# A change to a kernel

A Trainium2 kernel in raw Bass. Each change is traced through the code before it is run; then its result is given, and at the end why.

## The inputs

From the reference program:

~~~python
kernel_name = 'mk_hybrid_d2_jaxref_r8_c39de5'
~~~

The reference program's inputs, by name, type and shape:

~~~text
L0_attn_a_x: float32 [1, 2048, 128]
L0_attn_a_qkv_w: float32 [384, 128]
L0_attn_a_qkv_b: float32 [384]
L0_attn_a_out_w: float32 [128, 128]
L0_attn_a_out_b: float32 [128]
L0_attn_b_wq: float32 [128, 128]
L0_attn_b_bq: float32 [128]
L0_attn_b_wk: float32 [32, 128]
L0_attn_b_bk: float32 [32]
L0_attn_b_wv: float32 [32, 128]
L0_attn_b_bv: float32 [32]
L0_attn_b_wo: float32 [128, 128]
L0_attn_b_bo: float32 [128]
L0_ffn_Wq: float32 [128, 512]
L0_ffn_Wk: float32 [128, 512]
L0_ffn_Wv: float32 [128, 512]
L0_ffn_Wqa: float32 [128, 64]
L0_ffn_Wqb: float32 [64, 512]
L0_ffn_Wka: float32 [128, 64]
L0_ffn_Wkb: float32 [64, 512]
L0_ffn_Wg1a: float32 [128, 16]
L0_ffn_Wg1b: float32 [16, 512]
L0_ffn_bg1: float32 [512]
L0_ffn_Wg2a: float32 [128, 16]
L0_ffn_Wg2b: float32 [16, 512]
L0_ffn_bg2: float32 [512]
L0_ffn_We: float32 [128, 4]
L0_ffn_Wga: float32 [128, 64]
L0_ffn_Wgb: float32 [64, 512]
L0_ffn_norm_w: float32 [64]
L0_ffn_Wo: float32 [512, 128]
L1_attn_a_in_proj_w: float32 [128, 512]
L1_attn_a_conv_w: float32 [256, 1, 4]
L1_attn_a_conv_b: float32 [256]
L1_attn_a_x_proj_w: float32 [256, 40]
L1_attn_a_dt_proj_w: float32 [8, 256]
L1_attn_a_dt_proj_b: float32 [256]
L1_attn_a_A_log: float32 [256, 16]
L1_attn_a_Dparam: float32 [256]
L1_attn_a_out_proj_w: float32 [256, 128]
L1_attn_b_p20_decay_log: float32 [64]
L1_attn_b_p20_theta: float32 [64]
L1_attn_b_ctrl_W: float32 [128, 544]
L1_attn_b_ctrl_b: float32 [544]
L1_attn_b_p20c_W: float32 [128, 384]
L1_attn_b_qconv_w: float32 [128, 4]
L1_attn_b_kconv_w: float32 [128, 4]
L1_attn_b_vconv_w: float32 [128, 4]
L1_attn_b_mnorm_scale: float32 [8]
L1_attn_b_vnorm_scale: float32 [128]
L1_attn_b_ramp_logit: float32 [128]
L1_attn_b_out_W: float32 [256, 128]
L1_attn_b_out_b: float32 [128]
L1_ffn_gate_w: float32 [8, 128]
L1_ffn_gate_bias: float32 [8]
L1_ffn_w1: float32 [8, 128, 128]
L1_ffn_w3: float32 [8, 128, 128]
L1_ffn_w2: float32 [8, 128, 128]
L1_ffn_sw1: float32 [256, 128]
L1_ffn_sw3: float32 [256, 128]
L1_ffn_sw2: float32 [128, 256]
~~~

## The kernel

This version passes the check below. Parts that the changes do not touch are left out, as marked.

~~~python
import math
from contextlib import ExitStack
import concourse.bass as bass
from concourse import mybir
F32 = mybir.dt.float32
BF16 = mybir.dt.bfloat16
ALU = mybir.AluOpType
ACT = mybir.ActivationFunctionType
AX = mybir.AxisListType
N = 2048
D = 128
NT = N // 128
NB = N // 512
# ... lines 14 to 18 left out
    def inc(self):
        self.made += 1
        return self.sem, self.step
# ... lines 22 to 24 left out
    def wait_ge(self, signal, n):
        if n > 0 and self.past.get(signal, 0) < n:
            self.past[signal] = n
            if n > signal.given:
                self.engine.wait_ge(signal.sem, (n - signal.given) * signal.step)
class Context:
# ... lines 31 to 50 left out
    def keep_busy(self, bank, n):
        for _ in range(n):
            self.nc.tensor.matmul(bank, self.ident_bf[:, :], self.ident_bf[:, :].unsqueeze(1).broadcast_to([128, 4, 128]), start=True, stop=True)
# ... lines 54 to 69 left out
class LayerNorm:
    def __init__(self, g, mem, banks, x_in=(), pool_from=NB, first=0, ready=None, unread=None, space=None):
# ... lines 72 to 82 left out
        self.counted, self.deviations, self.turned, self.copied, self.scaled = self.signals
# ... lines 84 to 101 left out
    def apply(self, b):
        if b < self.first:
            return
        g = self.g
        on_pool = b >= self.pool_from
        queue, engine, scaled = (g.pool, g.nc.gpsimd, self.scaled_on_pool) if on_pool else (g.dve, g.nc.vector, self.scaled)
        queue.wait_ge(self.deviations, 2 * b + 2)
        for t in range(4 * b, 4 * b + 4):
            engine.tensor_scalar(self.xn[:, t, :], g.x_tok[:, t, :], self.mv[:, t, 0:1], self.rstd[:, t:t + 1], ALU.subtract, ALU.mult).then_inc(*scaled.inc())
    def deviation(self, b):
        if b < self.first:
            return
        g, r = self.g, self.rstd[:, 4 * b:4 * b + 4]
        g.act.wait_ge(self.counted, 2 * b + 2)
        g.nc.scalar.activation(r, self.mv[:, 4 * b:4 * b + 4, 1], ACT.Ln, bias=g.eps_ln[:, :]).then_inc(*self.deviations.inc())
        g.act.wait_ge(self.deviations, 2 * b + 1)
        g.nc.scalar.activation(r, r, ACT.Exp, scale=-0.5).then_inc(*self.deviations.inc())
    def turn(self, b):
        if b < self.first:
            return
        g = self.g
        for t in range(4 * b, 4 * b + 4):
            if b >= self.pool_from:
                g.pe.wait_ge(self.scaled_on_pool, t + 1 - 4 * self.pool_from)
            else:
                g.pe.wait_ge(self.scaled, t + 1)
            i = g.nc.tensor.transpose(self.banks[b][:, tile(t % 4)], self.xn[:, t, :], g.ident[:, :])
        i.then_inc(*self.turned.inc())
    def copy(self, b):
        if b < self.first:
            return
        g = self.g
        g.act.wait_ge(self.turned, b + 1)
        if self.unread:
            g.act.wait_ge(*self.unread(b))
        g.nc.scalar.copy(g.xnT[:, blk(b)], self.banks[b][:, :]).then_inc(*self.copied.inc())
def layer_norm_T(g, first=0):
    with ExitStack() as mem:
        norm = LayerNorm(g, mem, g.ps[0:NB], first=first)
        for b in range(NB):
            norm.statistics(b)
            if b > 0:
                norm.apply(b - 1)
            norm.deviation(b)
            if b > 0:
                norm.turn(b - 1)
                norm.copy(b - 1)
        norm.apply(NB - 1)
        norm.turn(NB - 1)
# ... lines 151 to 153 left out
class Ring:
    def __init__(self, banks, uses, readers, after=None):
        self.banks, self.uses, self.readers, self.after = banks, uses, readers, after
        self.at = {use: i for i, use in enumerate(uses)}
    def bank(self, u, t):
        return self.banks[self.at[u, t] % len(self.banks)]
    def read_out(self, i):
        u, t = self.uses[i]
        signal, per, first = self.readers[u]
        return signal, per * t + first
    def before(self, u, t):
# ... lines 165 to 167 left out
        return self.after.last(i + len(self.banks)) if self.after else (self.read_out(0)[0], 0)
    def last(self, k):
        return self.read_out(max(i for i in range(len(self.uses)) if i % len(self.banks) == k))
# ... lines 171 to 185 left out
def attention(g, w, weights_in, x_in=(), beside=None):
    nc, pe, dve, act, pool, sp = g.nc, g.pe, g.dve, g.act, g.pool, g.sp
    with ExitStack() as mem:
        norm = LayerNorm(g, mem, g.ps[4:8], x_in)
# ... lines 190 to 230 left out
        uses = []
        for n in steps:
            uses += [("exp", n, x) for x in range(2) if 0 <= n < UNITS_ALL]
            uses += [("turn", s, 0) for s in range(STAGES) if n == turn_at(s)]
        at = {use: i for i, use in enumerate(uses)}
        def bank(*use):
            return Eb[at[use] % 3]
        def bank_read(*use):
            i = at[use] - 3
            if i < 0:
                return (bias_made, 1) if i == -3 else (v_copied, NB)
            what, n, x = uses[i]
            return (exped, 2 * n + x + 1) if what == "exp" else (max_copied, n + 1)
# ... lines 244 to 250 left out
        def on_pe():
# ... lines 252 to 290 left out
            def scores(m, x):
                s, u = m // STAGE, m % STAGE
                p, t, b = s // NB, 4 * (s % NB) + u // NB, u % NB
                if p == 0:
                    pe.wait_ge(chosen_copied, b + 2)
                else:
                    pe.wait_ge(load_k[p % 2], 6 * ((p + 1) // 2))
                if p > 0:
                    pe.wait_ge(load_q[p % 2], 6 * ((p + 1) // 2))
                elif s > 0:
                    pe.wait_ge(chosen_copied, LATE_UNIT + s)
                pe.wait_ge(maxed, m - 1)
                nc.tensor.matmul(Mb[m % 2][:, blk(x)], Q[p % 2][half_of(x, ROWS), tile(t)], K[p % 2][half_of(x, ROWS), blk(b)], start=True, stop=True).then_inc(*scored.inc())
            def scores_T(n, x):
# ... lines 305 to 307 left out
                pe.wait_ge(*bank_read("exp", n, x))
                nc.tensor.matmul(bank("exp", n, x)[:, :], K[p % 2][half_of(x, ROWS + PARTS), tile(t)], Q[p % 2][half_of(x, ROWS + PARTS), blk(j)],
                                 start=True, stop=True).then_inc(*scored_T.inc())
            def turn_max(s):
                pe.wait_ge(max_split, 4 * (s + 1))
                pe.wait_ge(*bank_read("turn", s, 0))
                nc.tensor.matmul(bank("turn", s, 0)[0:8 * PARTS, 0:128], nparts[:, :, :, :].rearrange("p x r t -> p (x r t)"), g.ident_bf[:, :],
# ... lines 315 to 348 left out
            def project(j, c):
                if j == LAST:
                    pe.wait_ge(evacuated, STAGES)
                    g.keep_busy(PVb, (4, 6)[c])
# ... lines 353 to 357 left out
            g.keep_busy(PVb, 9)
            norm.turn(0)
            g.keep_busy(PVb, 3)
            norm.turn(1)
            project_unit(0)
            norm.turn(2)
            project_unit(1)
            norm.turn(3)
# ... lines 366 to 371 left out
            for n in steps:
# ... lines 373 to 375 left out
                if m < UNITS_ALL:
                    scores(m, 1)
                if 0 <= n < UNITS_ALL:
                    scores_T(n, 1)
                if m < UNITS_ALL:
                    scores(m, 0)
# ... lines 382 to 412 left out
        def on_dve():
# ... lines 414 to 426 left out
            norm.apply(0)
            norm.statistics(2)
            norm.apply(1)
            norm.statistics(3)
            norm.apply(2)
            split_rest(0)
            norm.apply(3)
# ... lines 434 to 481 left out
        def on_act():
# ... lines 483 to 513 left out
            norm.deviation(0)
            norm.deviation(1)
            norm.copy(0)
            norm.deviation(2)
            norm.copy(1)
            cut_high(0)
            norm.deviation(3)
# ... lines 521 to 540 left out
            def exponential(n, x):
                act.wait_ge(valued, 2 * ((n - RING) // 2 + 1))
                act.wait_ge(scored_T, 2 * n + x + 1)
                nc.scalar.activation(PT[:, n % RING, x, :], bank("exp", n, x)[:, :], ACT.Exp, scale=float(HD) ** -0.5).then_inc(*exped.inc())
            def copy_max(s):
# ... lines 546 to 548 left out
                nc.scalar.copy(nrows[:, :], bank("turn", s, 0)[0:8 * PARTS, 0:128]).then_inc(*max_copied.inc())
# ... lines 550 to 625 left out
        def on_sp():
# ... lines 627 to 637 left out
            def load_keys(loaded, p):
                for x in range(2):
                    h, r = 2 * p + x, 64 * x
                    for rows, parts in ((slice(r, r + 24), 3), (slice(r + 24, r + 40), 2), (slice(r + 40, r + 48), 1)):
                        nc.sync.dma_start(K[p % 2][rows, :], ks[0:parts, bass.ts(h, HD), :]).then_inc(*loaded.inc())
# ... lines 643 to 673 left out
        on_sp()
        on_pe()
        on_dve()
        on_act()
        g.rest(x_added)
        g.close(early, dmas, main, late, norm.signals, beside.signals if beside else ())
FH, DK = 8, 64
NEXP = 4
KD = FH * DK
ST = 1 + NEXP
# ... lines 684 to 693 stand in the diff
    with ExitStack() as mem:
        sb = lambda n, s, d=F32: mem.enter_context(nc.sbuf_tensor(f"{n}{g.uid()}", s, d))
        a1T, a2T = sb("low_rank_qk", [128, N]), sb("low_rank_gates", [128, N])
        ones_at, maskT = sb("bias_rows", [128, 1]), sb("expert_maskT", [NEXP, N])
        maskR = sb("expert_mask_rows", [128, N], BF16)
        selR = sb("expert_select", [128, NEXP, 128], BF16)
        head_ones = sb("head_ones", [128, 2, DK])
        mask, prob = sb("expert_mask", [128, NT, NEXP]), sb("expert_prob", [128, NT, NEXP])
        rw, rws, et = sb("expert_weight", [128, NT]), sb("expert_weight_scaled", [128, NT]), sb("expert_tmp", [128, NT])
        half, half_dense = sb("half_mask", [128, NT, NEXP, 8]), sb("half_dense", [128, 4, 8])
# ... lines 704 to 706 left out
        cum_s = sb("same_expert_cum", [128, NT, 128])
# ... lines 708 to 713 left out
        gk, ab = two("log_decay", [128, 2, KD]), sb("abs_logit", [128, 2, KD])
        eg, en = sb("exp_cum", [128, 2, KD]), sb("exp_neg_cum", [128, 2, KD])
# ... lines 716 to 727 left out
        Abank, Obank, Dbank = g.ps[3:5], g.ps[5:7], g.ps[7]
        logits = Dbank[:, 0:EARLY * NEXP].rearrange("p (t e) -> p t e", e=NEXP)
        turned_halves = Dbank[:, 256:512].rearrange("p (r s x) -> p r s x", r=4, x=8)[:, :, 8 - ST:8, :]
        norm = LayerNorm(g, mem, None, first=normed)
        zeroed, constants, masks_begun, rows_begun = s_zero = g.signals("states_zeroed constants masks_begun rows_begun")
        s_front = g.signals("low_made low_copied gates_low gates_copied logits_made routed logits_exped mask_turned mask_copied same_made same_masked rows_made")
        low_made, low_copied, gates_low, gates_copied, logits_made, routed, logits_exped, mask_turned, mask_copied, same_made, same_masked, rows_made = s_front
        s_gate = g.signals("gate_projected gate_exped gate_logged gate_sigmoid gate_made")
        gate_projected, gate_exped, gate_logged, gate_sigmoid, gate_made = s_gate
        s_gates = g.signals("gate_logits abs_made gate_exp gate_log gates_made cums_made exp_cums halves_made halves_exped halves_turned second_kept")
        gate_logits, abs_made, gate_exp, gate_log, gates_made, cums_made, exp_cums, halves_made, halves_exped, halves_turned, second_kept = s_gates
        s_keys = g.signals("v_made v_copied v_masked k_low k_steps k_exped k_made k_decayed q_low q_kept q_expert q_made q_dense")
        v_made, v_copied, v_masked, k_low, k_steps, k_exped, k_made, k_decayed, q_low, q_kept, q_expert, q_made, q_dense = s_keys
# ... lines 741 to 744 left out
        s_end = g.signals("squared gated sums_made sums_log rms_made normalised projected x_added")
        squared, gated, sums_made, sums_log, rms_made, normalised, projected, x_added = s_end
        readers = dict(g0=(gates_made, 2, 1), g1=(gates_made, 2, 2), v=(v_copied, 1, 1), klow=(k_steps, 7, 2), rs=(sums_log, 1, 1), gp=(gate_made, 1, 1),
                       cum0=(exp_cums, 2, 1), cum1=(exp_cums, 2, 2), rows=(halves_exped, 1, 1), out=(x_added, 1, 1), kvd=(state_added, 3, 0), k1=(k_decayed, 1, 1),
                       q2=(q_kept, 1, 1), tk1=(k1T, 1, 1), q1=(q_dense, 1, 1), tk0=(k0T, 1, 1), tq1=(q1T, 1, 1), tq0=(q0T, 1, 1),
                       turned=(norm.copied, 1, 1), low=(low_copied, 1, 1), glow=(gates_copied, 1, 1), mask=(mask_copied, 1, 1), same=(same_masked, 1, 1),
                       logit=(routed, 2, ROUTED_FIRST))
        uses = []
        for t in range(NT):
            tile_uses = [(u, t + USES_AHEAD.get(u, 1)) for u in TILE_USES if t + USES_AHEAD.get(u, 1) < NT]
# ... lines 755 to 762 stand in the diff
        ring = Ring(g.ps[0:3], uses, readers, entry)
        part = lambda u, t: entry if (u, t) in entry.at else ring
        bank, bank_read = lambda u, t: part(u, t).bank(u, t), lambda u, t: part(u, t).before(u, t)
        norm.banks = [bank("turned", b) for b in range(NB)]
        gate_bank = lambda t: entry.bank("gp", 0) if t == 0 else Dbank
        first_logits = lambda b: logits[:, 0:EARLY, :] if b == 0 else bank("logit", b)[:, 0:4 * NEXP].rearrange("p (t e) -> p t e", e=NEXP)
        unused = next(k for k in range(3) if ring.banks[k] is not bank("rs", NT - 1) and ring.banks[k] is not bank("out", NT - 1))
        def on_pool():
            nc.gpsimd.memset(ones_at[:, :], 0.0).then_inc(*constants.inc())
            pool.wait_ge(constants, 1)
# ... lines 773 to 833 left out
        def on_pe():
            def low_gates(b):
                pe.wait_ge(norm.copied, b + 1)
                pe.wait_ge(*bank_read("glow", b))
                nc.tensor.matmul(bank("glow", b)[0:113, :], w["Wa"][:, 128:241], g.xnT[:, blk(b)], start=True, stop=True).then_inc(*gates_low.inc())
            def low_rank(b):
                pe.wait_ge(*bank_read("low", b))
                nc.tensor.matmul(bank("low", b)[:, :], w["Wa"][:, 0:128], g.xnT[:, blk(b)], start=True, stop=True).then_inc(*low_made.inc())
            def route(b):
                if b > 0:
                    pe.wait_ge(*bank_read("logit", b))
# ... lines 845 to 847 left out
            def turn(b):
                pe.wait_ge(*bank_read("turned", b))
                norm.turn(b)
# ... lines 851 to 862 left out
            def gate_project(t):
                if t == 0:
                    pe.wait_ge(*entry.before("gp", 0))
                else:
                    pe.wait_ge(q_masked, t)
                pe.wait_ge(gates_copied, t // 4 + 1)
                for r in range(4):
                    i = nc.tensor.matmul(gate_bank(t)[:, tile(r)], w["Wc"][0:64, tile(r)], a2T[0:64, tile(t)], start=True, stop=True)
                i.then_inc(*gate_projected.inc())
            def gate_logit(t, k):
                u, r = f"g{k}", 64 + 32 * k
                pe.wait_ge(gates_copied, t // 4 + 1)
                pe.wait_ge(*bank_read(u, t))
                nc.tensor.matmul(bank(u, t)[:, :], a2T[r:r + 17, tile(t)], w["Wc"][r:r + 17, :], start=True, stop=True).then_inc(*gate_logits.inc())
            def values(t):
                pe.wait_ge(*bank_read("v", t))
                nc.tensor.matmul(bank("v", t)[:, :], g.xnT[:, tile(t)], w["Wp"][:, 1024:1536], start=True, stop=True).then_inc(*v_made.inc())
            def low_keys(t):
# ... lines 881 to 894 stand in the diff
                for r in range(2):
                    for k, lhs in ((0, half_dense[:, :, :]), (1, half[:, t, :, :])):
                        i = nc.tensor.matmul(bank("rows", t)[64 * r + 32 * k:64 * r + 32 * k + 32, 0:KD // 2], lhs.rearrange("p s x -> p (s x)"),
                                             every_other(gk[t % 2][:, k, :], r), start=True, stop=True)
                i.then_inc(*halves_made.inc())
            def turn_halves(t):
                pe.wait_ge(halves_exped, t + 1)
                pe.wait_ge(second_kept, t)
                pe.wait_ge(q_masked, t)
                pe.wait_ge(gate_made, t + 1 if t else 0)
                for c in range(2):
                    i = nc.tensor.transpose(Dbank[:, 256 + 128 * c:384 + 128 * c], eh_rows[:, tile(c)], g.ident[:, :])
                i.then_inc(*halves_turned.inc())
            def keys(t):
                pe.wait_ge(*bank_read("k1", t))
                nc.tensor.matmul(bank("k1", t)[:, :], g.xnT[:, tile(t)], w["Wp"][:, 512:1024], start=True, stop=True).then_inc(*k_made.inc())
            def low_queries(t):
                pe.wait_ge(*bank_read("q2", t))
                nc.tensor.matmul(bank("q2", t)[:, :], a1T[0:64, tile(t)], w["Wb"][0:64, :], start=True, stop=True).then_inc(*q_low.inc())
            def queries(t):
                pe.wait_ge(*bank_read("q1", t))
                nc.tensor.matmul(bank("q1", t)[:, :], g.xnT[:, tile(t)], w["Wp"][:, 0:512], start=True, stop=True).then_inc(*q_made.inc())
            def turn_heads(u, t, src, k):
                pe.wait_ge(*bank_read(u, t))
# ... lines 919 to 921 left out
            def turn_k1(t):
                pe.wait_ge(k_steps, 7 * t + 7)
                turn_heads("tk1", t, kg[t % 2], 1).then_inc(*k1_turned.inc())
# ... lines 925 to 927 left out
            def turn_q1(t):
                pe.wait_ge(q_expert, t + 1)
                turn_heads("tq1", t, qg, 1).then_inc(*q1_turned.inc())
            def turn_q0(t):
                pe.wait_ge(q_dense, t + 1)
                turn_heads("tq0", t, qg, 0).then_inc(*q0_turned.inc())
            def scores(t, k):
                q = t % 2
                pe.wait_ge((k0T, k1T)[k], t + 1)
                pe.wait_ge((q0T, q1T)[k], t + 1)
                for y in range(4):
                    for x in range(2):
                        if t == 0 and y == 0 and k == 0:
                            pe.wait_ge(*entry.last(3 + x))
                        if k == 0:
                            pe.wait_ge(state_added, 3 * (t - 1) + x + 1)
                        else:
                            pe.wait_ge(scores_masked, 4 * t + x + 1)
                        i = nc.tensor.matmul(Abank[x][:, tile(y)], kT[q][half_of(x), k, y, :], qT[q][half_of(x), k, y, :], start=True, stop=True)
                        if y == 3:
                            i.then_inc(*scored.inc())
            def spread_experts(t):
# ... lines 950 to 952 left out
                for e in range(NEXP):
                    i = nc.tensor.matmul(Dbank[:, tile(e)], selR[:, e, :], maskR[:, tile(t)], start=True, stop=True)
# ... lines 955 to 987 left out
            def update_dense(t):
                pe.wait_ge(*bank_read("kvd", t + 1))
# ... lines 990 to 992 left out
            def sum_squares(t):
                pe.wait_ge(squared, t + 1)
                pe.wait_ge(*bank_read("rs", t))
                nc.tensor.matmul(bank("rs", t)[:, :], head_ones[:, :, :].rearrange("p x e -> p (x e)"), flat(o_q), start=True, stop=True).then_inc(*sums_made.inc())
            def project(t):
                pe.wait_ge(normalised, t + 1)
                pe.wait_ge(*bank_read("out", t))
# ... lines 1000 to 1003 left out
            g.keep_busy(Dbank, 9)
            turn(0)
            g.keep_busy(Dbank, 2)
            low_gates(0)
            route(0)
            low_rank(0)
            gate_logit(0, 0)
            gate_logit(0, 1)
            low_keys(0)
            low_queries(0)
            turn_mask(entry, 0)
# ... lines 1015 to 1029 stand in the diff
            for t in range(NT):
# ... lines 1031 to 1041 stand in the diff
                    gate_project(t + 1)
                if t + 2 < NT:
                    gate_logit(t + 2, 0)
                    gate_logit(t + 2, 1)
                inter(t)
                if not after:
                    pe.wait_ge(*ring.last(unused))
                    g.keep_busy(ring.banks[unused], 15)
                intra(t)
                if after:
                    update(t, 0)
                    update(t, 1)
                    update_dense(t)
                    keys(t + 1)
                    queries(t + 1)
                if not after:
                    g.keep_busy(ring.banks[unused], 5)
                sum_squares(t)
                if not after:
                    g.keep_busy(ring.banks[unused], 8)
                if after:
                    turn_k0(t + 1)
                    turn_q0(t + 1)
# ... lines 1065 to 1073 stand in the diff
                if t in LATE_MASKS:
                    same_expert(ring, LATE_MASKS[t])
                if t == LATE_BLOCKS:
                    for b in range(1, NB):
                        low_gates(b)
                        low_rank(b)
                        route(b)
        def on_dve():
            def highest_logit(b):
                r, done = slice(4 * b, 4 * b + 4), 0 if b == 0 else ROUTED_FIRST + 2 * b - 2
# ... lines 1084 to 1112 left out
            def mask_same(r, b):
# ... lines 1114 to 1116 left out
                nc.vector.tensor_tensor(cum_s[:, 4 * b:4 * b + 4, :], same, four(g.cum[:, :]), ALU.mult)
                nc.vector.tensor_tensor(tri_s[:, 4 * b:4 * b + 4, :], same, four(g.tri[:, :]), ALU.mult).then_inc(*same_masked.inc())
            def weigh_gate(t):
                dve.wait_ge(gate_sigmoid, t + 1)
                dve.wait_ge(gated, t - 1)
                nc.vector.scalar_tensor_tensor(flat(gate[t % 2]), gate_bank(t)[:, :], w["norm"], sg[:, :], ALU.mult, ALU.mult).then_inc(*gate_made.inc())
            def finish_gates(t):
                for k in range(2):
                    dve.wait_ge(gate_log, t + 1)
                    dve.wait_ge(halves_made, t - 1)
                    nc.vector.scalar_tensor_tensor(gk[t % 2][:, k, :], bank(f"g{k}", t)[:, :], 0.0, ab[:, k, :], ALU.min, ALU.subtract).then_inc(*gates_made.inc())
# ... lines 1128 to 1135 left out
            def normalise_keys(t):
# ... lines 1137 to 1147 left out
                dve.wait_ge(exp_cums, 2 * t + 2)
                nc.vector.tensor_tensor(k[:, 1, :], k[:, 1, :], en[:, 1, :], ALU.mult).then_inc(*k_steps.inc())
            def decay_keys(t):
                dve.wait_ge(k_made, t + 1)
                dve.wait_ge(exp_cums, 2 * t + 1)
                dve.wait_ge(kv_dense, t - 1)
                nc.vector.tensor_tensor(kg[t % 2][:, 0, :], bank("k1", t)[:, :], en[:, 0, :], ALU.mult).then_inc(*k_decayed.inc())
            def expert_queries(t):
                dve.wait_ge(q_kept, t + 1)
                dve.wait_ge(exp_cums, 2 * t + 2)
                nc.vector.tensor_tensor(qg[:, 1, :], qg[:, 1, :], eg[:, 1, :], ALU.mult).then_inc(*q_expert.inc())
            def dense_queries(t):
                dve.wait_ge(q_made, t + 1)
                dve.wait_ge(q0_turned, t)
                nc.vector.scalar_tensor_tensor(qg[:, 0, :], bank("q1", t)[:, :], DK ** -0.5, eg[:, 0, :], ALU.mult, ALU.mult).then_inc(*q_dense.inc())
# ... lines 1163 to 1176 left out
            def mask_queries(t):
# ... lines 1178 to 1180 left out
                nc.vector.tensor_tensor(qm[:, :, :, :], qT[t % 2][:, 1, :, :].unsqueeze(1).broadcast_to([128, NEXP, 4, 128]),
                                        Dbank[:, :].rearrange("p (e t) -> p e t", e=NEXP).unsqueeze(2).broadcast_to([128, NEXP, 4, 128]), ALU.mult).then_inc(*q_masked.inc())
# ... lines 1183 to 1198 left out
            norm.statistics(0)
            norm.apply(0)
            norm.statistics(1)
            highest_logit(0)
            choose_experts(0, first)
            norm.statistics(2)
            subtract_max(0)
            finish_gates(0)
            mask_same(entry, 0)
            normalise_keys(0)
# ... lines 1209 to 1215 stand in the diff
            for t in range(NT):
# ... lines 1217 to 1228 stand in the diff
                    expert_queries(t + 1)
                if t + 2 < NT:
                    finish_gates(t + 2)
                if after:
                    add_state(t, 0)
                    add_state(t, 1)
                    add_state_dense(t)
# ... lines 1236 to 1242 stand in the diff
                if t == LATE_BLOCKS:
                    for b in range(1, NB):
                        highest_logit(b)
                    choose_experts(1, others)
                if t in LATE_MASKS:
                    mask_same(ring, LATE_MASKS[t])
        def on_act():
            def copy_low_gates(b):
                act.wait_ge(gates_low, b + 1)
                act.wait_ge(constants, 3)
# ... lines 1253 to 1256 left out
            def exp_logits(k, r):
                act.wait_ge(routed, 2 if k == 0 else ROUTED_FIRST + 6)
                nc.scalar.activation(prob[:, r, :], prob[:, r, :], ACT.Exp).then_inc(*logits_exped.inc())
# ... lines 1260 to 1262 left out
            def sigmoid(t):
                act.wait_ge(gate_projected, t + 1)
                act.wait_ge(gate_made, t)
                nc.scalar.activation(sg[:, :], gate_bank(t)[:, :], ACT.Exp, scale=-1.0).then_inc(*gate_exped.inc())
# ... lines 1267 to 1269 left out
                nc.scalar.activation(sg[:, :], sg[:, :], ACT.Exp, scale=-1.0).then_inc(*gate_sigmoid.inc())
            def gate_magnitude(t):
                for k in range(2):
                    act.wait_ge(gate_logits, 2 * t + k + 1)
                    act.wait_ge(gates_made, 2 * t)
                    nc.scalar.activation(ab[:, k, :], bank(f"g{k}", t)[:, :], ACT.Abs).then_inc(*abs_made.inc())
            def softplus(t):
                act.wait_ge(abs_made, 2 * t + 2)
                nc.scalar.activation(ab[:, :, :], ab[:, :, :], ACT.Exp, scale=-1.0).then_inc(*gate_exp.inc())
                act.wait_ge(gate_exp, t + 1)
                nc.scalar.activation(ab[:, :, :], ab[:, :, :], ACT.Ln, bias=1.0).then_inc(*gate_log.inc())
            def copy_values(t):
                act.wait_ge(v_made, t + 1)
                act.wait_ge(kv_dense, t - 1)
                nc.scalar.copy(v_t[t % 2][:, :, :].rearrange("p h e -> p (h e)"), bank("v", t)[:, :]).then_inc(*v_copied.inc())
            def keep_queries(t):
                act.wait_ge(q_low, t + 1)
                act.wait_ge(q1_turned, t)
                act.wait_ge(routed, 7 if t < EARLY else ROUTED)
                nc.scalar.activation(qg[:, 1, :], bank("q2", t)[:, :], ACT.Copy, scale=rws[:, t:t + 1]).then_inc(*q_kept.inc())
# ... lines 1290 to 1301 stand in the diff
                nc.scalar.activation(eh_rows[:, :], bank("rows", t)[:, 0:KD // 2], ACT.Exp, scale=1 / 16.0).then_inc(*halves_exped.inc())
            def copy_k1T(t):
                act.wait_ge(k1_turned, t + 1)
                nc.scalar.copy(kT[t % 2][:, 1, :, :].rearrange("p r t -> p (r t)"), bank("tk1", t)[:, :]).then_inc(*k1T.inc())
            def copy_q1T(t):
                act.wait_ge(q1_turned, t + 1)
                nc.scalar.copy(qT[t % 2][:, 1, :, :].rearrange("p r t -> p (r t)"), bank("tq1", t)[:, :]).then_inc(*q1T.inc())
            def copy_k0T(t):
                act.wait_ge(k0_turned, t + 1)
                nc.scalar.copy(kT[t % 2][:, 0, :, :].rearrange("p r t -> p (r t)"), bank("tk0", t)[:, :]).then_inc(*k0T.inc())
# ... lines 1312 to 1323 left out
            def rms(t):
                act.wait_ge(sums_made, t + 1)
                nc.scalar.activation(flat(o_q), bank("rs", t)[:, :], ACT.Ln, bias=g.eps_ln[:, :], scale=1.0 / DK).then_inc(*sums_log.inc())
                act.wait_ge(sums_log, t + 1)
                nc.scalar.activation(flat(o_q), flat(o_q), ACT.Exp, scale=-0.5).then_inc(*rms_made.inc())
            first, others = slice(0, EARLY), slice(EARLY, NT)
            norm.deviation(0)
            norm.copy(0)
            copy_low_gates(0)
            exp_logits(0, first)
            copy_low_rank(0)
            gate_magnitude(0)
            copy_mask(entry, 0)
            softplus(0)
# ... lines 1338 to 1361 stand in the diff
                    softplus(t + 2)
                if after:
                    sigmoid(t + 1)
                copy_out(t)
                square(t)
                rms(t)
                if after:
                    copy_k0T(t + 1)
# ... lines 1370 to 1378 stand in the diff
                        copy_low_rank(b)
                    exp_logits(1, others)
                if t in LATE_MASKS:
                    copy_mask(ring, LATE_MASKS[t])
        on_pool()
        on_pe()
        on_dve()
        on_act()
        g.rest(x_added)
        g.close(s_zero, norm.signals, s_front, s_gate, s_gates, s_keys, s_turn, s_out, s_end)
# ... lines 1389 to 1391 left out
def mamba(g, w, weights_in):
    nc, pe, dve, act, pool = g.nc, g.pe, g.dve, g.act, g.pool
    with ExitStack() as mem:
# ... lines 1395 to 1406 left out
        norm = LayerNorm(g, mem, g.ps[3:7])
# ... lines 1408 to 1421 left out
        uses = []
        for b in range(NB):
            uses += [(u, b + 1) for u in FRONT_USES if b + 1 < NB]
            uses += [("out", b - 1)] if b > 0 else []
            uses += [(u, b + 1) for u in ("p2", "p3") if b + 1 < NB]
            uses += [("v0", b + 2)] if b + 2 < NB else []
        ring = Ring(g.ps[7:8], uses + [("out", NB - 1)], readers, after=entry)
        part = lambda u, b: entry if (u, b) in entry.at else ring
        bank, before = lambda u, b: part(u, b).bank(u, b), lambda u, b: part(u, b).before(u, b)
# ... lines 1431 to 1487 left out
        def on_pe():
# ... lines 1489 to 1505 left out
            def rows(b):
# ... lines 1507 to 1551 left out
            g.keep_busy(Eb[0], 7)
# ... lines 1553 to 1555 left out
            norm.turn(0)
            convolve(0, 0, (3, 2, 1, 0))
            convolve(0, 1, (3, 2, 1, 0))
            norm.turn(1)
            norm.turn(2)
            norm.turn(3)
            rows(0)
# ... lines 1563 to 1571 left out
            for m in range(M):
# ... lines 1573 to 1576 left out
                if b + 1 < NB:
                    if n in (0, 1):
                        convolve(b + 1, 1, (3, 2) if n == 0 else (1, 0))
                    if n == 3:
                        rows(b + 1)
# ... lines 1582 to 1593 left out
        def on_dve():
# ... lines 1595 to 1662 left out
            norm.apply(0)
# ... lines 1664 to 1668 left out
            for b in range(1, NB):
                norm.apply(b)
# ... lines 1671 to 1688 left out
        def on_act():
# ... lines 1690 to 1722 left out
            def exponential(b):
                act.wait_ge(dt_read, 4 * b + 4)
                nc.scalar.activation(ee[:, :, :], ee[:, :, :], ACT.Exp, scale=-1.0).then_inc(*e_made.inc())
# ... lines 1726 to 1733 left out
            def decay(m):
# ... lines 1735 to 1737 left out
                for c in range(2):
                    act.wait_ge(scanned, 2 * m + c - 2)
                    nc.scalar.activation(decay_bank(m, c)[:, :], dt[:, c, unit_blk(m)], ACT.Exp, scale=negA[:, c, m % NS:m % NS + 1]).then_inc(*decay_made.inc())
# ... lines 1741 to 1747 left out
            for c in range(2):
                for q in range(CONV):
                    nc.scalar.activation(diagonal[:, c, q, :], g.ident[:, :], ACT.Copy, scale=w["conv_w"][:, c, q:q + 1]).then_inc(*diagonal_made.inc())
            nc.scalar.activation(negA[:, :, :], w["A_log"], ACT.Exp).then_inc(*A_exped.inc())
            norm.deviation(0)
            norm.deviation(1)
            norm.copy(0)
            norm.deviation(2)
            norm.deviation(3)
# ... lines 1757 to 1818 left out
def moe(g, w, weights_in, beside=None, store=None, normed=0, ahead=0):
    nc, pe, dve, act, pool = g.nc, g.pe, g.dve, g.act, g.pool
    with ExitStack() as mem:
# ... lines 1822 to 1831 left out
        norm = LayerNorm(g, mem, (g.ps[7], g.ps[6], g.ps[5], g.ps[7]), first=normed)
# ... lines 1833 to 1862 left out
        def on_pe():
# ... lines 1864 to 1895 left out
            if not normed:
                g.keep_busy(Bb[1], 14)
            norm.turn(0)
            norm.turn(1)
# ... lines 1900 to 1902 left out
            norm.turn(2)
# ... lines 1904 to 1907 left out
            norm.turn(3)
# ... lines 1909 to 1927 left out
            for r in range(len(shared), len(runs)):
# ... lines 1929 to 1931 left out
                if in_last(r, 4):
                    pe.wait_ge(following.copied, runs[r][1] - 4)
                    following.turn(runs[r][1] - 4)
            down_project(len(runs) - 1)
        def on_dve():
# ... lines 1937 to 1997 left out
            norm.apply(0)
            norm.apply(1)
            norm.statistics(2)
            norm.statistics(3)
            norm.apply(2)
            norm.apply(3)
# ... lines 2004 to 2024 left out
            for r in range(len(shared), len(runs)):
# ... lines 2026 to 2031 left out
                if in_last(r, 3):
                    following.apply(u - 3)
            add_x(len(runs) - 1)
        def on_act():
# ... lines 2036 to 2042 left out
            norm.deviation(0)
            norm.deviation(1)
            norm.copy(0)
            norm.deviation(2)
            norm.copy(1)
            norm.deviation(3)
# ... lines 2049 to 2054 left out
            nc.scalar.activation(sc[:, :, :], sc[:, :, :], ACT.Exp).then_inc(*logits_exped.inc())
            nc.scalar.preload_act_table(ACT.Silu)
            for r in range(1, len(runs)):
# ... lines 2058 to 2061 left out
                if ahead and r == routed_unit(NB - 1, 1):
                    nc.scalar.preload_act_table_set("natural_log_exp_and_others")
                    for b in range(ahead):
                        following.deviation(b)
# ... lines 2066 to 2089 left out
class RotationAngles:
# ... lines 2091 to 2096 left out
    def on_act(self):
# ... lines 2098 to 2105 left out
        nc.scalar.activation(cc(8), self.decay_log, ACT.Exp).then_inc(*self.decays.inc())
        act.wait_ge(self.decays, 1)
        nc.scalar.activation(cc(9), cc(8), ACT.Exp, scale=-1.0).then_inc(*self.decays.inc())
# ... lines 2109 to 2203 left out
def delta(g, w, tables, decay_start, made, weights_in):
    nc = g.nc
    with ExitStack() as mem:
# ... lines 2207 to 2209 left out
        q, k, bv = sb("queries", [128, N]), sb("keys", [128, N]), sb("beta_values", [128, N])
# ... lines 2211 to 2216 left out
        KN, KB, QB = [spread_out(flat[:, 0:N + N // HD], HD + 1)], [spread_out(flat[:, 2 * N:3 * N], HD)], [spread_out(pad[:, 0:N], HD)]
# ... lines 2218 to 2223 left out
        S = [sb(f"state{i}", [128, 2, SEG, HD + 1]) for i in range(2)]
# ... lines 2225 to 2256 left out
def delta_front(g, w, tables, r, weights_in, constants, swap, ones, npT, bd, selk, k, bv, dec, by_step, ramp, pad, KN, KB, QB):
    nc, pe, dve, act, pool = g.nc, g.pe, g.dve, g.act, g.pool
    with ExitStack() as mem:
# ... lines 2260 to 2269 left out
        dsts, squares, norm = (q, k, bv), (x2, x1), (pads[0], pads[1])
# ... lines 2271 to 2284 left out
        s_dve = g.signals("sine_made key_steps query_steps turned rested scanned unturned npd_made p20_added normed copied_on_dve cosine_turned keys_scaled values_scaled")
        sine_made, key_steps, query_steps, turned, rested, scanned, unturned, npd_made, p20_added, normed, copied_on_dve, cosine_turned, keys_scaled, values_scaled = s_dve
        CONSTANTS = 8 + HD
        rows = [(ap, home, i) for ap, home in ((keys_by_step, KB), (scaled_by_step, KN), (queries_by_step, QB)) for i in range(HD)]
# ... lines 2289 to 2292 left out
        row_home = lambda m: rows[m][1][:, :, :, rows[m][2]]
# ... lines 2294 to 2307 left out
        def on_pe():
            def turn(src, before, b):
                pe.wait_ge(sine_made, before + b + 1)
                nc.tensor.matmul(g.ps[b], swap[:, :], src[:, blk(b)], start=True, stop=True).then_inc(*swapped.inc())
# ... lines 2312 to 2339 left out
            def spread_row(m):
                source, _, i = rows[m]
# ... lines 2342 to 2355 left out
            for b in range(NORMED_AHEAD):
                turn(g.xnT, -NB, b)
            control(0, 0)
            ln.turn(NB - 1)
# ... lines 2360 to 2362 left out
            turn(g.xnT, -NB, NB - 1)
# ... lines 2364 to 2370 left out
            for b in range(NB):
                turn(inv, 0, b)
# ... lines 2373 to 2389 left out
        def on_dve():
# ... lines 2391 to 2403 left out
            ln.apply(NB - 1)
# ... lines 2405 to 2408 left out
            nc.vector.tensor_tensor(npT[:, :], npT[:, :], x2[:, :], ALU.add).then_inc(*turned.inc())
            dve.wait_ge(turned, 1)
# ... lines 2411 to 2464 left out
        def on_act():
# ... lines 2466 to 2470 left out
            def inverse_norm(n):
# ... lines 2472 to 2475 left out
                nc.scalar.activation(norm[i][:, blk(b)], norm[i][:, blk(b)], ACT.Exp, scale=-0.5).then_inc(*norms_exp.inc())
            ln.deviation(NB - 1)
# ... lines 2478 to 2497 left out
            for b in range(NB):
                act.wait_ge(sums_made, b + 1)
                nc.scalar.activation(CT[:, blk(b)], g.ps[b], ACT.Ln, bias=g.eps_rms[:, :], scale=1.0 / D).then_inc(*var_log.inc())
                act.wait_ge(var_log, b + 1)
                nc.scalar.activation(CT[:, blk(b)], CT[:, blk(b)], ACT.Exp, scale=-0.5).then_inc(*var_exp.inc())
# ... lines 2503 to 2515 left out
            for m in range(3 * HD):
                if not by_dve[m]:
                    if rows[m][0] is scaled_by_step:
# ... lines 2519 to 2529 left out
def delta_steps(g, w, selk, by_step, bv, dec, KN, KB, QB, S, ou, npT, ones, gt, base):
    nc, pe, dve, act, pool = g.nc, g.pe, g.dve, g.act, g.pool
    with ExitStack() as mem:
# ... lines 2533 to 2540 left out
        signals = g.signals("cleared start_made spread copied products predicted updates_made state_added decayed queried summed outs_copied base_made base_read gates_made gates_read")
        cleared, start_made, spread, copied, products, predicted, updates_made, state_added, decayed, queried, summed, outs_copied, base_made, base_read, gates_made, gates_read = signals
# ... lines 2543 to 2549 left out
        uses = []
        for s in range(STEPS):
            ahead = EACH * (s // GRP + 1) + SPREADS * (s % GRP)
            if s // GRP + 1 < GROUPS:
                uses += [("row", m) for m in range(ahead, min(ahead + SPREADS, EACH * (s // GRP + 2)))]
            if base_at(s) is not None:
                uses.append(("base", base_at(s)))
        at = {use: i for i, use in enumerate(uses)}
        bank = lambda *use: g.ps[at[use] % 4]
        def bank_read(*use):
            i = at[use] - 4
            if i < 0:
                return copied, 0
            kind, n = uses[i]
            return (copied, copies_of(n)) if kind == "row" else (base_read, n + 1)
# ... lines 2565 to 2580 left out
        def on_pe():
            def spread_row(m):
                grp, n = m // EACH, m % EACH
                cols = sources[n // HD][:, grp * GRP * SEG:(grp + 1) * GRP * SEG]
                pe.wait_ge(*bank_read("row", m))
# ... lines 2586 to 2595 left out
            def project_base(t):
                pe.wait_ge(*bank_read("base", t))
                nc.tensor.matmul(bank("base", t)[:, 0:128], npT[:, tile(t)], w["out"][:, 1, :], start=True, stop=False)
                nc.tensor.matmul(bank("base", t)[:, 0:128], ones[:, :], w["out_b"], start=False, stop=True).then_inc(*base_made.inc())
            def project_gate(t):
# ... lines 2601 to 2604 left out
                nc.tensor.matmul(o, ones[:, :], w["gate_b"], start=False, stop=True).then_inc(*gates_made.inc())
# ... lines 2606 to 2647 left out
        def on_act():
# ... lines 2649 to 2667 left out
            def make_gate(b):
                act.wait_ge(gates_made, 4 * b + 4)
# ... lines 2670 to 2691 left out
def delta_end(g, w, bd, q, gt, base, ramp, KB, QB, fin, S0, ou, spare, from_steps):
    nc, pe, dve, act, pool = g.nc, g.pe, g.dve, g.act, g.pool
    of_steps, outs_copied, base_read, gates_read = from_steps
    with ExitStack() as mem:
# ... lines 2696 to 2701 left out
        scale = float(HD) ** -0.5
# ... lines 2703 to 2706 left out
        def on_pool():
# ... lines 2708 to 2716 left out
            for b in range(NB - 1):
# ... lines 2718 to 2720 left out
                following.apply(b)
        def on_pe():
# ... lines 2723 to 2746 left out
            def finish(b, k):
# ... lines 2748 to 2751 left out
                if k == 6 and b > 0:
                    pe.wait_ge(summed, b)
                    following.turn(b - 1)
# ... lines 2755 to 2760 left out
            for b, k in late:
                if k in (3, 5):
                    g.keep_busy(g.ps[1], (11, 9)[k == 5])
                finish(b, k)
        def on_dve():
            nc.vector.tensor_scalar(ramp[:, :], w["mnorm"], scale, None, ALU.mult).then_inc(*scale_made.inc())
# ... lines 2767 to 2805 left out
        def on_act():
            for b in range(NB):
                act.wait_ge(summed, b + 1)
                nc.scalar.activation(t1[:, blk(b)], o_[:, blk(b)], ACT.Square, scale=scale).then_inc(*squared.inc())
                if b > 0:
                    following.deviation(b - 1)
                act.wait_ge(norms_made, b + 1)
                nc.scalar.activation(t2[:, blk(b)], g.ps[2], ACT.Ln, bias=g.eps_rms[:, :], scale=1.0 / HD).then_inc(*norms_log.inc())
                act.wait_ge(norms_log, b + 1)
                nc.scalar.activation(t2[:, blk(b)], t2[:, blk(b)], ACT.Exp, scale=-0.5).then_inc(*norms_exp.inc())
# ... lines 2816 to 2841 left out
def build(nc):
# ... lines 2843 to 2852 left out
    g.ident, g.tri, g.cum = keep("ident", [128, 128]), keep("tri", [128, 128]), keep("cum", [128, 128])
# ... lines 2854 to 2856 left out
    g.ones_row, rows = keep("ones_row", [1, 128]), keep("row_biases_sb", [128, 2 * D])
# ... lines 2858 to 2867 left out
    nc.gpsimd.memset(rows[:, :], 0.0).then_inc(*row_zeroed.inc())
    def load_mixer(name, k):
        a = src[name]
        nc.sync.dma_start(mixer_w[:, 0:a.shape[1]], a).then_inc(*mixer_in.inc())
        if k is not None:
            sp.wait_ge(row_zeroed, 1)
            nc.sync.dma_start(rows[0:1, :], row_src[k:k + 1, :]).then_inc(*mixer_in.inc())
# ... lines 2875 to 2898 left out
    nc.vector.tensor_scalar(g.cum[:, :], g.tri[:, :], g.half_col[:, 0:1], None, ALU.subtract).then_inc(*cum_made.inc())
    nc.vector.tensor_copy(g.ident_bf[:, :], g.ident[:, :]).then_inc(*cum_made.inc())
    nc.scalar.preload_act_table_set("natural_log_exp_and_others")
    row_1, row_2 = rows[0:1, 0:D], rows[0:1, D:2 * D]
# ... lines 2903 to 2914 left out
    with ExitStack() as mem:
# ... lines 2916 to 2923 left out
        delta(g, dict(views(mixer_w, DELTA_COLS), gate_b=rows[:, 0:D], out_b=rows[:, D:2 * D]), tables, rotation[:, 7:8], made, mixer_in)
    def store(b):
        rows = out[0].rearrange("(t p) d -> p t d", p=128)
        nc.sync.dma_start(rows[:, 4 * b:4 * b + 4, :], g.x_tok[:, 4 * b:4 * b + 4, :]).then_inc(*stored.inc())
# ... lines 2928 to 2930 left out
def kernel(**a):
# ... lines 2932 to 2937 left out
    rows = [b[256:384], a["L0_attn_a_out_b"]]
# ... lines 2939 to 2944 left out
    rows += [again(f("bv")), f("bo")]
# ... lines 2946 to 2970 left out
    rows += [b[416:544], f("out_b")]
    inputs = dict(x=a["L0_attn_a_x"][0], attn_a=attn_a, attn_b=attn_b, gla=gla, mamba=mamba_w, moe=moe_w, delta=delta_w,
                  row_biases=np.concatenate(rows).reshape(-1, 256))
# ... lines 2974 to 2978 left out
~~~

## The check

Each version is built for the chip and then run in the instruction-level simulator with its race detector on. The run must end, and the outputs must be finite and agree with the reference within bounds. A version can fail by a data race, a semaphore race, a deadlock, NaN or inf, wrong values, a read of memory that it has not written, or a refusal by the build. The simulator fills memory that was never written with NaN and refuses most reads of bytes that still belong to an earlier tile.

## Change 1, to the kernel above

~~~diff
--- before.py
+++ after.py
@@ -684,10 +684,10 @@
 EARLY, ROUTED_FIRST, ROUTED = 4, 13, 30
 TILE_USES = "cum0 cum1 v rows q2 klow g0 g1 kvd k1 q1 rs tk0 tq0 tk1 tq1 out".split()
 USES_AHEAD = dict(rs=0, out=0, g0=2, g1=2)
-LATE_TURNS, LATE_BLOCKS = 0, 1
+LATE_TURNS, LATE_BLOCKS = {0: (1,), 1: (2, 3)}, 1
 LATE_MASKS = {2: 1, 3: 2, 4: 3}
 ENTRY_USES = (("turned", 0), ("glow", 0), ("low", 0), ("g0", 0), ("g1", 0), ("klow", 0), ("q2", 0), ("mask", 0), ("v", 0), ("same", 0),
-              ("cum0", 0), ("cum1", 0), ("k1", 0), ("q1", 0), ("g0", 1), ("g1", 1), ("gp", 0), ("rows", 0), ("tk1", 0), ("tq1", 0),
+              ("cum0", 0), ("cum1", 0), ("k1", 0), ("q1", 0), ("rows", 0), ("g0", 1), ("g1", 1), ("tk1", 0), ("tq1", 0), ("gp", 0),
               ("tk0", 0), ("tq0", 0))
 def gla_ffn(g, w, weights_in, normed=0):
     nc, pe, dve, act, pool = g.nc, g.pe, g.dve, g.act, g.pool
@@ -755,8 +755,8 @@
             if t in LATE_MASKS:
                 tile_uses = tile_uses[:-1] + [("mask", LATE_MASKS[t]), tile_uses[-1], ("same", LATE_MASKS[t])]
             uses += tile_uses
-            if t == LATE_TURNS:
-                uses = uses[:-1] + [("turned", b) for b in range(1, NB)] + uses[-1:]
+            if t in LATE_TURNS:
+                uses = uses[:-1] + [("turned", b) for b in LATE_TURNS[t]] + uses[-1:]
             if t == LATE_BLOCKS:
                 uses += [(u, b) for b in range(1, NB) for u in ("glow", "low", "logit")]
         entry = Ring(g.ps[0:7], ENTRY_USES, readers)
@@ -881,14 +881,13 @@
                 pe.wait_ge(*bank_read("klow", t))
                 pe.wait_ge(low_copied, t // 4 + 1)
                 nc.tensor.matmul(bank("klow", t)[:, :], a1T[64:128, tile(t)], w["Wb"][64:128, :], start=True, stop=True).then_inc(*k_low.inc())
-            def cumulate(t):
-                for k, lhs in ((0, g.cum[:, :]), (1, cum_s[:, t, :])):
-                    u = f"cum{k}"
-                    pe.wait_ge(gates_made, 2 * t + k + 1)
-                    if k == 1:
-                        pe.wait_ge(same_masked, t // 4 + 1)
-                    pe.wait_ge(*bank_read(u, t))
-                    nc.tensor.matmul(bank(u, t)[:, :], lhs, gk[t % 2][:, k, :], start=True, stop=True).then_inc(*cums_made.inc())
+            def cumulate(t, k):
+                u = f"cum{k}"
+                pe.wait_ge(gates_made, 2 * t + k + 1)
+                if k == 1:
+                    pe.wait_ge(same_masked, t // 4 + 1)
+                pe.wait_ge(*bank_read(u, t))
+                nc.tensor.matmul(bank(u, t)[:, :], (g.cum[:, :], cum_s[:, t, :])[k], gk[t % 2][:, k, :], start=True, stop=True).then_inc(*cums_made.inc())
             def halves(t):
                 pe.wait_ge(*bank_read("rows", t))
                 pe.wait_ge(masks_begun, 3)
@@ -1015,15 +1014,15 @@
             values(0)
             same_expert(entry, 0)
             keys(0)
+            g.keep_busy(Dbank, 2)
+            cumulate(0, 0)
+            halves(0)
+            cumulate(0, 1)
+            queries(0)
             gate_logit(1, 0)
             gate_logit(1, 1)
-            queries(0)
-            cumulate(0)
-            halves(0)
-            g.keep_busy(Dbank, 6)
-            gate_project(0)
+            turn_k1(0)
             turn_halves(0)
-            turn_k1(0)
             turn_q1(0)
             turn_k0(0)
             turn_q0(0)
@@ -1031,11 +1030,16 @@
                 after = t + 1 < NT
                 scores(t, 0)
                 spread_experts(t)
+                if t == 0:
+                    gate_project(0)
+                    scores(0, 1)
                 if after:
-                    cumulate(t + 1)
+                    cumulate(t + 1, 0)
+                    cumulate(t + 1, 1)
                     values(t + 1)
                     halves(t + 1)
-                scores(t, 1)
+                if t > 0:
+                    scores(t, 1)
                 if after:
                     low_keys(t + 1)
                     low_queries(t + 1)
@@ -1065,9 +1069,8 @@
                     turn_halves(t + 1)
                     turn_k1(t + 1)
                     turn_q1(t + 1)
-                if t == LATE_TURNS:
-                    for b in range(1, NB):
-                        turn(b)
+                for b in LATE_TURNS[t] if t in LATE_TURNS else ():
+                    turn(b)
                 if t in LATE_MASKS:
                     turn_mask(ring, LATE_MASKS[t])
                 project(t)
@@ -1209,7 +1212,6 @@
             expert_queries(0)
             decay_keys(0)
             dense_queries(0)
-            finish_gates(1)
             dve.wait_ge(zeroed, 2)
             state_decay(0)
             norm.statistics(3)
@@ -1217,12 +1219,11 @@
                 after = t + 1 < NT
                 mask_scores(t, 0)
                 if t == 0:
-                    weigh_gate(0)
+                    finish_gates(1)
                 mask_queries(t)
                 mask_scores(t, 1)
-                if t == LATE_TURNS:
-                    for b in range(1, NB):
-                        norm.apply(b)
+                if t == 0:
+                    weigh_gate(0)
                 if after:
                     subtract_max(t + 1)
                     normalise_keys(t + 1)
@@ -1236,7 +1237,11 @@
                     decay_keys(t + 1)
                     dense_queries(t + 1)
                     weigh_gate(t + 1)
+                if t in (0, 1):
+                    norm.apply(2 * t + 1)
                 normalise(t)
+                if t == 0:
+                    norm.apply(2)
                 if after:
                     state_decay(t + 1)
                 add_x(t)
@@ -1290,12 +1295,11 @@
             def exp_keys(t):
                 act.wait_ge(k_steps, 7 * t + 2)
                 nc.scalar.activation(kg[t % 2][:, 1, :], kg[t % 2][:, 1, :], ACT.Exp).then_inc(*k_exped.inc())
-            def exp_cumulated(t):
-                for k in range(2):
-                    act.wait_ge(cums_made, 2 * t + k + 1)
-                    act.wait_ge(q_dense, t)
-                    nc.scalar.activation(eg[:, k, :], bank(f"cum{k}", t)[:, :], ACT.Exp, scale=1 / 16.0)
-                    nc.scalar.activation(en[:, k, :], bank(f"cum{k}", t)[:, :], ACT.Exp, scale=-1 / 16.0).then_inc(*exp_cums.inc())
+            def exp_cumulated(t, k):
+                act.wait_ge(cums_made, 2 * t + k + 1)
+                act.wait_ge(q_dense, t)
+                nc.scalar.activation(eg[:, k, :], bank(f"cum{k}", t)[:, :], ACT.Exp, scale=1 / 16.0)
+                nc.scalar.activation(en[:, k, :], bank(f"cum{k}", t)[:, :], ACT.Exp, scale=-1 / 16.0).then_inc(*exp_cums.inc())
             def exp_half(t):
                 act.wait_ge(halves_made, t + 1)
                 act.wait_ge(halves_turned, t)
@@ -1338,24 +1342,28 @@
             copy_values(0)
             keep_queries(0)
             exp_keys(0)
+            exp_cumulated(0, 0)
+            exp_half(0)
+            exp_cumulated(0, 1)
             gate_magnitude(1)
-            exp_cumulated(0)
-            softplus(1)
-            exp_half(0)
             copy_k1T(0)
             copy_q1T(0)
             copy_k0T(0)
             copy_q0T(0)
+            softplus(1)
             sigmoid(0)
-            for b in range(1, NB):
-                norm.deviation(b)
             for t in range(NT):
                 after = t + 1 < NT
                 if after:
-                    exp_cumulated(t + 1)
+                    exp_cumulated(t + 1, 0)
+                    exp_cumulated(t + 1, 1)
                     copy_values(t + 1)
                     exp_half(t + 1)
                     keep_queries(t + 1)
+                if t == 0:
+                    for b in range(1, NB):
+                        norm.deviation(b)
+                if after:
                     exp_keys(t + 1)
                 if t + 2 < NT:
                     gate_magnitude(t + 2)
@@ -1370,9 +1378,8 @@
                     copy_q0T(t + 1)
                     copy_k1T(t + 1)
                     copy_q1T(t + 1)
-                if t == LATE_TURNS:
-                    for b in range(1, NB):
-                        norm.copy(b)
+                for b in LATE_TURNS[t] if t in LATE_TURNS else ():
+                    norm.copy(b)
                 if t == LATE_BLOCKS:
                     for b in range(1, NB):
                         copy_low_gates(b)
~~~

### Trace

1. Hunks, in order.
- `LATE_TURNS` becomes a dict, tile 0 turning block 1 and tile 1 turning blocks 2 and 3. `ENTRY_USES` moves `rows` to place 14 and `gp` to 19, which remaps seven PSUM banks.
- `uses` inserts `turned` entries per tile.
- `cumulate` takes `k`.
- PE prologue: keep_busy on `Dbank` drops to 2 and moves, halves goes between the two cumulates, gate_logit(1) comes later, turn_k1 goes before turn_halves.
- PE loop: gate_project(0) and scores(0,1) follow spread_experts(0), before the cumulates of tile 1.
- PE turns follow the dict.
- DVE: finish_gates(1) enters tile 0; weigh_gate(0) follows mask_scores(0,1); norm.apply is spread over tiles 0 and 1.
- ACT: exp_cumulated is split, softplus(1) is later, deviations 1..3 enter tile 0, copies follow the dict.

2. New entry places modulo 7: turned 0, glow 1, low 2, g0 3, g1 4, klow 5, q2 6; mask 7→0, v 8→1, same 9→2, cum0 10→3, cum1 11→4, k1 12→5, q1 13→6; rows 14→0, (g0,1) 15→1, (g1,1) 16→2, tk1 17→3, tq1 18→4, gp 19→5, tk0 20→6, tq0 21→0. The waits of the moved uses become:
- rows: mask_copied 1
- (g0,1): v_copied 1
- (g1,1): same_masked 1
- tk1: exp_cums 1
- tq1: exp_cums 2
- gp: k_decayed 1
- tk0: q_dense 1
- tq0: halves_exped 1

Each names the real last reader. PE's write order matches the list except that gp is written after tk0 and tq0; these are different banks, so that is harmless.

3. Does halves(0) read `gk[0][:, 1, :]` too early? `halves` waits only for its bank and `masks_begun` 3, and it formerly followed both cumulates (gates_made 2, same_masked 1). Now only gates_made 1 is directly ahead. But keys(0) is earlier on PE and waits `bank_read("k1", 0)`: place 12 minus 7 is klow, reader `(k_steps, 7, 2)`, so k_steps 2. Those increments come from `normalise_keys(0)`, which DVE issues after finish_gates(0) and mask_same(entry, 0). The Trainium skill, on VectorE, holds the next op until the pipe empties, and its same-engine staleness warning concerns DVE ops reading without a semaphore. Here another engine waits on a later completion, as PE does with `cum_s` behind `same_masked`. The gates are therefore ordered ahead of halves(0).

4. `half[:, t]` is the other operand of that matmul, and its writer is left out. The waits formerly ahead of it that are now behind are gates_made 2, same_masked 1, q_kept 1 and v_copied 1. A DVE writer in choose_experts or mask_same precedes k_steps 2; no other publication is visible. Nothing printed breaks here.

5. keep_busy(Dbank, 2) now precedes cumulate(0,0). Could it overwrite the router logits in `Dbank[:, 0:16]` before they are read? exp_logits(0) waits routed 2 on ACT, and softplus(0) follows it, giving gate_log 1. finish_gates(0) waits on that, and k_steps 2 follows. keys(0) waits k_steps 2 before the filler. The logit reader count is two per block, so the logits have been read. The later filler of 6 carried no wait away.

6. Prologue cycles.
- ACT: exp_cumulated(0,0) needs cums_made 1; exp_half(0) needs halves_made 1; exp_cumulated(0,1) needs cums_made 2. PE issues exactly that order.
- queries(0) waits q_kept 1, which ACT makes earlier.
- gate_magnitude(1) needs gate_logits 4 and gates_made 2; both logits precede turn_k1 on PE.
- turn_k1(0) waits k_steps 7, whose printed last step needs exp_cums 2. The rest of normalise_keys is left out; a dependence on halves_turned there would be circular, but the turned halves serve the states, and state_decay(0) comes later on DVE.
- turn_halves(0) has halves_exped 1 and a zero gate_made wait.

7. Tile 0 cycles. PE: scores(0,0), spread, gate_project(0), scores(0,1), cumulate(1,0). scores(0,0) waits k0T, q0T and entry.last(3), last(4), now tk1 and tq1, so k1T 1 and q1T 1; all four copies precede sigmoid(0) on ACT. DVE mask_scores(0,0) then runs, and finish_gates(1) needs gate_log 2 from softplus(1), which precedes sigmoid(0). mask_queries follows spread. scores(0,1) needs scores_masked 1 and 2. weigh_gate(0) needs gate_sigmoid 1, from sigmoid(0), from gate_project(0), which waits only k_decayed 1 and gates_copied 1. No circle is visible. spread's own waits are left out; a gate_made wait there would be fatal, but `turn_halves` already carries gate_made for later tiles, and tile 0's gate never lies in Dbank.

8. Handover to the ring of three banks. Its first uses wait entry.last(0) = tq0 (q0T 1), last(1) = (g0,1) (gates_made 3), last(2) = (g1,1) (gates_made 4). cumulate(1,0), cumulate(1,1) and values(1) wait on finish_gates(1), issued on DVE before anything that depends on those uses. Live.

9. gp now lies in ps[5], which is `Obank[0]`. Its readers are sigmoid(0) and weigh_gate(0), both possibly unfinished when inter(0) starts. Do waits ahead of inter(0) cover them? halves(1) waits exp_cums 3, which ACT makes after sigmoid(0). For weigh_gate(0), gate_project(1) waits only q_masked 1, which precedes it; gate_logit(2,1) waits q_kept 2, from ACT. Nothing printed reaches gate_made 1. The body of `inter` is left out. `scores` asks `entry.last(3 + x)` for its banks; the same query on 5 and 6 would return gate_made 1 by itself, without a cycle, since weigh_gate(0) needs nothing from inter. This remains unverified.

10. Late turns. Ring at tile 0: tk0 tq0 tk1 tq1 turned1 out0; turned1 waits q0T 2, out0 waits k1T 2. At tile 1: turned2 waits q0T 3, turned3 k1T 3, out1 q1T 3, glow1 norm.copied 3, low1 norm.copied 4. PE turns before project in both tiles, matching the uses. The total count is unchanged, and `unused` is recomputed from the banks.

11. Layer norm. Deviations 1..3 need counted up to 8, given by statistics(3) before DVE's loop. apply(1) precedes normalise(0), and project(0) follows turn(1): no circle. apply(2) runs in tile 0 and apply(3) in tile 1 ahead of turn(3), so scaled reaches 16. add_x(0) and add_x(1) touch tiles 0 and 1, while the applies read tiles 4 to 15. ACT's copies come after copy_q1T, and copy(1) precedes exp_cumulated(2), so cum1 of tile 2, waiting norm.copied 2, is met. values(4) runs in tile 3, after low_gates(3) waited copied 4.

12. Middle trip t = 5: cumulate(6,0), cumulate(6,1), values, halves, then scores(5,1), as before. exp_cumulated keeps its q_dense wait. Last trip t = 15: no successor; scores(15,1) runs under t > 0 and the late lookups yield empty loops.

13. Weighing: every printed dependence closes, including the wait that halves lost. The riskiest new access is inter(0) writing ps[5] while the gate is read there. Its closing line is not printed, though the ring's computed last-reader query would give gate_made 1. The second is `gk` in halves(0), closed by `bank_read("k1", 0)`. The forecast is a pass, with a data race on ps[5] as the main alternative.

Verdict before the run: it passes the check (chance of passing: 79 in 100).

### Result

The version failed with a data race.

~~~text
RaceCondition: Single-core race (core 0)
READ(log_decay0_141) without proper synchronization with prior op WRITE(log_decay0_141) which is DVE instruction #687, but this READ is only synchronized with DVE instructions through #686.
Prior Instruction I-13802 : DVE TensorScalarPtr out=[dt.float32@log_decay0_141_set+512:[[1024, 128], [1, 512]]] in=[dt.float32@banks_set+2048:[[4096, 128], [1, 512]], 0, dt.float32@abs_logit_143_set+512:[[1024, 128], [1, 512]]] op0=AluOpType.min reverse0=False op1=AluOpType.subtract reverse1=False apply_transpose=False is_tensor_scalar_addr=False is_scalar_tensor_tensor=True is_tensor_tensor_scan=False negate_second_output=False  update:S[gates_made_186]++1
Current Instruction I-11157 :  PE Matmult out=[dt.float32@banks_set+131072:[[4096, 32], [1, 256]]] in=[dt.float32@log_decay0_141_set+512:[[1024, 128], [256, 2], [1, 128]], dt.float32@half_mask_119_set:[[512, 128], [1, 32]]] start_tensor_calc=True stop_tensor_calc=True tile_size=(128, 32) tile_position=(0, 32) 
~~~

## Trying a fix

PE reads `log_decay0` at +512, which is `gk[0][:, 1, :]`, in `halves(0)` (k = 1, tile position 32). DVE #687, the `scalar_tensor_tensor` of `finish_gates(0)` for k = 1, wrote it and raises `gates_made` to 2. PE is synchronised only through #686, likely the k = 0 write behind `gates_made` 1. The change put `halves(0)` between the cumulates, ahead of the `gates_made` 2 wait in `cumulate(0, 1)`. The `k_steps` 2 wait of `keys(0)` does not help: those two steps likely belong to `subtract_max(0)`, which precedes `finish_gates(0)`. `halves(t)` must wait for both gates itself, `gates_made` 2t + 2; this keeps the new order. `cumulate(0, 1)` now follows `halves_made` 1, but `exp_cums` 2 in `normalise_keys(0)` covers its read before `finish_gates(2)`.

~~~diff
--- before.py
+++ after.py
@@ -890,4 +890,5 @@
                 nc.tensor.matmul(bank(u, t)[:, :], (g.cum[:, :], cum_s[:, t, :])[k], gk[t % 2][:, k, :], start=True, stop=True).then_inc(*cums_made.inc())
             def halves(t):
+                pe.wait_ge(gates_made, 2 * t + 2)
                 pe.wait_ge(*bank_read("rows", t))
                 pe.wait_ge(masks_begun, 3)
~~~

The wait orders both `gk` writes ahead of `halves(0)`. `finish_gates(0)` needs nothing from `halves(0)`, so no circle forms, and in later tiles `cumulate(t, 1)` has already waited for the same count. Two risks remain behind unprinted lines: the writer of `half`, and `inter(0)` writing ps[5] while `weigh_gate(0)` reads the gate there. The latter probably asks `entry.last`, as `scores` does, so a pass is likelier. Chance of passing: 77 in 100.

The patched version passed the check.

The run confirms that the wait removes the reported race and that no second one shows; the patched version was not run on a chip. It cures the fault. The order of the prologue stays, though `halves(0)` can no longer overlap the second gate's write. The same wait before the call would also serve. That `subtract_max(0)` makes `k_steps` 1 and 2 rests on left-out lines and was not tested.

## Why change 1 failed

The deciding rule, from the message and the Trainium skill's architecture page, is that engines order each other only through semaphores. Before the change `cumulate(0)` ran both k ahead of `halves(0)`, so `pe.wait_ge(gates_made, 2 * t + k + 1)` covered both gates. A chip would be exposed too: the matmul may read `gk` before it is written. How often it would happen was not measured.

The trace in hindsight. Step 3 asked the right question and closed it falsely, by assuming which routine makes the first two `k_steps`. The printed DVE order is `subtract_max(0)`, `finish_gates(0)`, `mask_same(entry, 0)`, `normalise_keys(0)`, and `exp_keys` waits `7 * t + 2` before its Exp. So those steps are likely the maximum and its subtraction, ahead of the gates.

Step 5 leans on the same count to place `gate_log` 1 before the filler, so that reason is unsound as well. Step 4 leans on it too: a writer in `choose_experts(0, first)` would come before those two steps, but one in `mask_same(entry, 0)` would not. Its list of waits also omits `exp_cums` 1, for which the old place of `rows`, seven after `cum0`, made `halves(0)` wait. Step 1 counts seven remapped banks, but six uses change place and only banks 0 to 5 change what they hold. Step 2 is wrong, harmlessly, that only `gp` leaves the list's order: PE also writes `k1` before `cum0`, and `rows` before `cum1` and `q1`, all in different banks. Step 13 repeats the false closure as "including the wait that halves lost".

Step 9's doubt over ps[5] is untouched by the repair, and the patched version passed the check.

To carry over. When a routine is moved ahead of another on the same engine, list the waits it inherited from that other. For each one that its own reads or writes need, find a wait that still covers it before the first such access. Before letting a different semaphore's count stand in for one, establish which call makes that count and where that call lies in the writer's queue.
